# A change to a kernel

A Trainium2 kernel in raw Bass. Each change is traced through the code before it is run; then its result is given, and at the end why.

## The inputs

From the reference program:

~~~python
kernel_name = 'mk_prb_d1_jaxref_r4_42e5b3'
~~~

The reference program's inputs, by name, type and shape:

~~~text
L0_attn_x: float32 [8, 512, 256]
L0_attn_in_proj_w: float32 [512, 256]
L0_attn_in_proj_b: float32 [512]
L0_attn_conv_w: float32 [256, 1, 4]
L0_attn_conv_b: float32 [256]
L0_attn_bc_w: float32 [32, 256]
L0_attn_bc_b: float32 [32]
L0_attn_dt_w: float32 [256, 256]
L0_attn_dt_b: float32 [256]
L0_attn_A_log: float32 [256, 16]
L0_attn_D: float32 [256]
L0_attn_out_w: float32 [256, 256]
L0_attn_out_b: float32 [256]
L0_attn_ln_g: float32 [256]
L0_attn_ln_b: float32 [256]
L0_ffn_rw1: float32 [256, 256]
L0_ffn_rb1: float32 [256]
L0_ffn_rw2: float32 [256, 8]
L0_ffn_rb2: float32 [8]
L0_ffn_we1: float32 [8, 256, 1024]
L0_ffn_be1: float32 [8, 1024]
L0_ffn_we2: float32 [8, 1024, 256]
L0_ffn_be2: float32 [8, 256]
~~~

## The kernel

This version passes the check below. Parts that the changes do not touch are left out, as marked.

~~~python
from contextlib import ExitStack
import concourse.bass as bass
from concourse import mybir
from concourse.alu_op_type import AluOpType as ALU
ACT = mybir.ActivationFunctionType
AX = mybir.AxisListType
F32 = mybir.dt.float32
BF16 = mybir.dt.bfloat16
I32 = mybir.dt.int32
P = 128
B, L, D = 8, 512, 256
KD = D // P
NST, TAPS = 16, 4
E, H, TOPK = 8, 1024, 2
KH = H // P
TOK = B * L
TT = TOK // P
TB = L // P
EPS = 1e-5
MT = TOPK * TOK // P + E - 1
STEPS = 9
assert STEPS * B - 1 == MT
MC = MT + 3
PARTS = 96
BW = H + D
# ... lines 26 to 36 stand in the diff
def build(nc, x, cols, rows, wmix, wroute, brows, we1, we2, consts, constb, out):
    ctx = ExitStack()
    with ctx:
        def sb(name, shape, dt=F32):
            return ctx.enter_context(nc.sbuf_tensor(name, shape, dt))
# ... lines 42 to 51 stand in the diff
        wm = sb("wm", [P, KD, NW])
        col = sb("col", [P, NCOL])
        aneg = col[:, C_AL:C_AL + KD * NST].rearrange("p (k n) -> p k n", k=KD)
        gam = sb("gam", [P, D])
# ... lines 56 to 63 stand in the diff
        wslot = sb("wslot", [P, MC])
        stat = sb("stat", [P, TB, 6])
        mv = sb("mv", [P, TB, 2])
        rstd = sb("rstd", [P, TB])
        ring = sb("ring", [P, RING, KD, L])
        da = sb("da", [P, DECAYS, KD, L])
        xx = sb("xx", [P, 2, KD, L])
# ... lines 71 to 84 stand in the diff
        rt_i = sb("rt_i", [P, TB], I32)
        scrap = sb("scrap", [P, 4])
        rt_t = sb("rt_t", [P, TB])
        RSQ = 12
# ... lines 89 to 110 left out
        def flat(a):
            return a.rearrange("p k l -> p (k l)")
# ... lines 113 to 116 left out
        mv1 = head[:, 6 * TT:8 * TT].rearrange("p (t s) -> p t s", s=2)
# ... lines 118 to 126 stand in the diff
        rv = [gs, dtt]
        wr = th[:, 0:KD * 264].rearrange("p (k n) -> p k n", k=KD)
# ... lines 129 to 146 left out
        s_const_stage2 = sem("s_const_stage2")
# ... lines 148 to 157 left out
        with nc.Block() as block:
# ... lines 159 to 189 left out
                def statistics(n):
                    if n % 2 == 0:
                        dve.wait_ge(s_x[n // 2], 16)
                    for t in range(n * TB, n * TB + TB):
                        dve.bn_stats(stat1[:, t, :], xall[:, t, :]).then_inc(s_stats, 1)
                    dve.wait_ge(s_stats, n * TB + TB)
                    for t in range(n * TB, n * TB + TB):
                        dve.bn_aggr(mv1[:, t, :], stat1[:, t, :]).then_inc(s_meanvar, 1)
                def invert(piece):
                    at = slice(piece * 2 * TB, (piece + 1) * 2 * TB)
                    dve.wait_ge(s_meanvar, (piece + 1) * 2 * TB)
                    rsqrt(dve, rstd1[:, at], mv1[:, at, 1], ti1[:, at], tf1[:, at], s_rsqrt, piece * RSQ)
# ... lines 202 to 267 left out
            def _(act):
# ... lines 269 to 271 left out
                act.dma_start(gam[:, :], rows[0:D].partition_broadcast(P)).then_inc(s_const_rows, 16)
                act.dma_start(rowb, rows[D:2 * D + E].partition_broadcast(P)).then_inc(s_const_rows, 16)
# ... lines 274 to 280 stand in the diff
                        act.wait_ge(s_turned, h * 4 + 2 * q + k + 1)
                        act.activation(xtb[q][:, k, :], psum[f"up{k}"][:, :], ACT.Copy).then_inc(s_xt_copied, 1)
# ... lines 283 to 310 left out
        lg, rank, beats, top0, top1, incl, slot, tmp, nslot = et[:9]
# ... lines 312 to 314 left out
        both = th[:, P:2 * P].bitcast(BF16)
# ... lines 316 to 322 left out
        CH = 8
# ... lines 324 to 332 left out
        s_counts = sem("s_counts")
# ... lines 334 to 340 left out
        s_sum = sem("s_sum")
        s_scanned = sem("s_scanned")
# ... lines 343 to 345 left out
        s_xtok = sem("s_xtok")
        s_fr_ready = sem("s_fr_ready")
        s_fr_read = sem("s_fr_read")
        s_tap0 = sem("s_tap0")
# ... lines 350 to 367 stand in the diff
        s_ln_stats = sem("s_ln_stats")
# ... lines 369 to 381 left out
        CT = KD * (TAPS - 1)
# ... lines 383 to 400 stand in the diff
                    sync.dma_start(xtok[:, :, :], xn_v[b]).then_inc(s_xtok, 16)
# ... lines 402 to 410 left out
                def load_w1(b, i):
                    j, q = b * STEPS + i, i % WBUF
                    e = sync.value_load(te_i[0:1, bass.ds(j, 1)], min_val=0, max_val=E - 1)
                    if positive(b) or i >= WBUF:
# ... lines 415 to 435 stand in the diff
                    pool.wait_ge(s_tables, 2)
                    if j > 0:
                        pool.wait_ge(s_x_turned, j)
                    pool.indirect_dma_start(xg[:, :], None, xn_d[:, :],
                                            bass.IndirectOffsetOnAxis(ap=gid[:, j:j + 1], axis=0)).then_inc(s_gathered, 16)
# ... lines 441 to 447 stand in the diff
                                            bounds_check=TOK - 1, oob_is_err=False,
                                            compute_op=ALU.add).then_inc(s_scattered, 16)
                def add_state(b, i, r):
# ... lines 451 to 453 left out
# ... lines 454 to 460 stand in the diff
                    pool.tensor_tensor(xtok[:, :, :], xtok[:, :, :],
                                       gam[:, :].unsqueeze(1).to_broadcast([P, TB, D]), ALU.mult).then_inc(s_ln_scaled, 1)
# ... lines 463 to 466 left out
                def step(b, i, prev=None, last=False):
# ... lines 468 to 472 left out
                    if not (last and i == STEPS - 1):
# ... lines 474 to 480 stand in the diff
                pool.wait_ge(s_const_rows, 48)
                n = [0]
                def link(ins):
                    n[0] += 1
                    ins.then_inc(s_bias_step, 1)
                    pool.wait_ge(s_bias_step, n[0])
# ... lines 487 to 516 left out
# ... lines 517 to 531 stand in the diff
                pool.wait_ge(s_out_rows, 16 * 2 * B)
            @block.scalar
            def _(act):
# ... lines 535 to 549 left out
                def gate_in(b, m, f):
                    if positive(b) and m == 0:
                        act.wait_ge(s_y_gated, b)
                    act.wait_ge(s_fr_ready, f + 1)
                    act.activation(gs[:, m, :], psum["fr"][:, :], ACT.Silu,
                                   bias=col[:, C_INB + KD + m:C_INB + KD + m + 1]).then_inc(s_fr_read, 1)
                def conv_act(b):
                    act.wait_ge(s_taps, (b + 1) * CT)
# ... lines 558 to 579 stand in the diff
                                   bias=col[:, C_DTB + m:C_DTB + m + 1]).then_inc(s_fr_read, 1)
                def exp_dt(b):
                    act.wait_ge(s_softplus, b * 4 + 2)
                    act.activation(sp[:, :, :], sp[:, :, :], ACT.Exp, scale=-1.0).then_inc(s_softplus, 1)
                def ln_dt(b):
# ... lines 585 to 592 stand in the diff
                    for m in range(KD):
                        act.activation(y[:, m, :], xc[:, m, :], ACT.Copy, scale=col[:, C_D + m:C_D + m + 1]).then_inc(s_y_start, 1)
                def decay(b, i, r):
# ... lines 596 to 627 left out
                def normalise(b):
                    act.wait_ge(s_ln_shift, b + 1)
# ... lines 630 to 669 stand in the diff
# ... lines 670 to 680 left out
# ... lines 681 to 700 stand in the diff
                dve.wait_ge(s_a, 1)
                dve.tensor_scalar(aneg, aneg, -1.0, None, ALU.mult).then_inc(s_a, 1)
                dve.wait_ge(s_pad, 1)
                def tap(b, m, t):
# ... lines 705 to 708 left out
# ... lines 709 to 728 stand in the diff
                    dve.wait_ge(s_softplus, b * 4 + 4)
                    dve.scalar_tensor_tensor(dtt[:, :, :], xsv, 0.0, sp[:, :, :], ALU.max, ALU.add).then_inc(s_dt, 1)
# ... lines 731 to 779 stand in the diff
                    dve.wait_ge(s_a, 2)
                    dve.wait_ge(s_ln_stats, counted)
                    for j in range(TB):
                        dve.bn_aggr(mv[:, j, :], stat[:, j, :]).then_inc(s_ln_meanvar, 1)
                def invert(b, n):
                    if n == 0:
                        dve.wait_ge(s_ln_meanvar, b * TB + TB)
                    rsqrt_part(dve, n, rstd[:, :], mv[:, :, 1], rt_i[:, :], rt_t[:, :], s_ln_rsqrt, b * RSQ)
                def shift(b):
# ... lines 789 to 832 stand in the diff
                    ins.then_inc(s_link, 1)
                    dve.wait_ge(s_link, steps[0])
# ... lines 835 to 863 left out
                dve.tensor_tensor(l01[:, 0:TT], af[:, TT:2 * TT], af[:, 0:TT], ALU.subtract).then_inc(s_diff, 1)
                for m in range(KD):
# ... lines 866 to 872 stand in the diff
                link(dve.tensor_tensor(tmp, cnt.unsqueeze(2).to_broadcast([P, E, TT]),
# ... lines 874 to 876 left out
# ... lines 877 to 883 stand in the diff
                    link(dve.tensor_reduce(slotf[:, k * TT:(k + 1) * TT], tmp.rearrange("p e t -> p t e"), AX.X, ALU.add))
# ... lines 885 to 896 left out
                def one_hot(i, q, first=False):
# ... lines 898 to 908 left out
                    if q == 0:
                        dve.wait_ge(s_tile_onehot, i * 2 + 1)
                        dve.tensor_tensor(ov[q][:, :, 0, :], oa[q],
                                          idv[:, bass.ts(i * 2, CH)].unsqueeze(2).to_broadcast([P, CH, MC]),
                                          ALU.mult).then_inc(s_ids_in[0], 1)
                for q in range(2):
# ... lines 915 to 922 stand in the diff
                big = nslot_big.rearrange("p (c e) -> p c e", e=E)
# ... lines 924 to 930 left out
                dve.tensor_copy(wslot[:, :], psum["up0"][:, MC:2 * MC]).then_inc(s_tables, 1)
# ... lines 932 to 954 stand in the diff
                dve.wait_ge(s_ln_rsqrt, B * RSQ)
# ... lines 956 to 962 left out
            def _(pe):
                def project(at, rows_out, f, src):
                    if positive(f):
                        pe.wait_ge(s_fr_read, f)
                    for k in range(KD):
                        mm = pe.matmul(psum["fr"][0:rows_out, :], wm[:, k, at:at + rows_out], src[:, k, :],
                                       start=(k == 0), stop=(k == KD - 1))
                    mm.then_inc(s_fr_ready, 1)
                def proj_in(b, m, f):
                    if m == 0:
                        pe.wait_ge(s_xnt, b * 16 + 16)
# ... lines 974 to 1011 stand in the diff
                        pe.wait_ge(s_hidden, j * 2 - 1)
                    for k in range(KD):
                        mm = pe.transpose(tr_x[:, k * P:(k + 1) * P], xg[:, k * P:(k + 1) * P], ident[:, :])
                    mm.then_inc(s_x_turned, 1)
                def expert(j):
                    return pe.value_load(te_i[0:1, bass.ds(j, 1)], min_val=0, max_val=E - 1)
# ... lines 1018 to 1034 left out
                def down(j, e, half):
# ... lines 1036 to 1043 left out
                    for k in range(half * KH // 2, (half + 1) * KH // 2):
# ... lines 1045 to 1091 stand in the diff
                def chunk(i, q, first, last):
# ... lines 1093 to 1112 left out
                for h in range(2):
# ... lines 1114 to 1130 stand in the diff
    import ml_dtypes
# ... lines 1132 to 1135 left out
    def by_part(v):
# ... lines 1137 to 1144 stand in the diff
    brows[E, H:BW] = a["attn_out_b"]
    lay = {
        "x": a["attn_x"].reshape(TOK, D),
        "cols": np.concatenate([by_part(a["attn_in_proj_b"]), a["attn_conv_w"].reshape(KD, P, TAPS).transpose(1, 0, 2).reshape(P, -1),
                                by_part(a["attn_conv_b"]), by_part(a["attn_dt_b"]), by_part(a["attn_D"]),
# ... lines 1150 to 1156 stand in the diff
        "we2": a["ffn_we2"],
# ... lines 1158 to 1162 left out
        np.eye(P, dtype=np.float32), one * p, one * np.arange(MC, dtype=np.float32),
# ... lines 1164 to 1169 left out
    for name in _ORDER:
        v = np.ascontiguousarray(lay[name])
        arrays[f"in_{name}"] = v
        args.append(nc.dram_tensor(f"in_{name}", v.shape, mybir.dt.from_np(v.dtype), kind="ExternalInput").ap())
# ... lines 1174 to 1177 left out
~~~

## The check

Each version is built for the chip and then run in the instruction-level simulator with its race detector on. The run must end, and the outputs must be finite and agree with the reference within bounds. A version can fail by a data race, a semaphore race, a deadlock, NaN or inf, wrong values, a read of memory that it has not written, or a refusal by the build. The simulator fills memory that was never written with NaN and refuses most reads of bytes that still belong to an earlier tile.

## Change 1, to the kernel above

~~~diff
--- before.py
+++ after.py
@@ -26,11 +26,12 @@
 WBUF = 3
 RING = 4
 DECAYS = 4
+REPS = 3
 HBUF = 2
-assert NST % RING == 0
 assert STEPS % WBUF == 0
 C_INB, C_CW, C_CB, C_DTB, C_D, C_AL, C_RB1, C_BCB, NCOL = 0, 4, 12, 14, 16, 18, 50, 52, 53
-W_IN, W_BC, W_DT, W_OUT, NW = 0, 512, 608, 864, 1120
+NBC = 2 * NST
+W_IN, W_BC, W_DT, W_OUT, NW = 0, 512, 544, 800, 1056
 K_ID, K_IOTA, K_J, K_128, K_RST, K_TOK, K_PAD, NK = 0, 128, 256, 256 + MC, 288 + MC, 544 + MC, 576 + MC, 577 + MC
 def held(eng, value):
     return value if isinstance(value, int) else eng.to_reg(value)
@@ -42,10 +43,13 @@
         def sem(name):
             return ctx.enter_context(nc.semaphore(name))
         psum = {n: ctx.enter_context(nc.psum_tensor("ps_" + n, [P, 512], F32))
-                for n in ("up0", "up1", "yx", "bb", "bc", "fr")}
+                for n in ("up0", "up1", "yx", "fr")}
+        u = ctx.enter_context(nc.psum_tensor("ps_u", [P, KD, L], F32))
+        psum["before"], psum["totals"] = u[:, 0, :], u[:, 1, :]
         drive = ctx.enter_context(nc.psum_tensor("ps_drive", [P, KD, L], F32))
         psum["tr0"], psum["tr1"] = drive[:, 0, :], drive[:, 1, :]
         xn_d = nc.dram_tensor("xn_scratch", [TOK, D], F32, kind="Internal").ap()
+        bc_d = nc.dram_tensor("bc_scratch", [B * NST, 2 * L], F32, kind="Internal").ap()
         xnt_d = nc.dram_tensor("xnt_scratch", [B * P, KD * L], F32, kind="Internal").ap()
         w1s = sb("w1s", [P, WBUF, KD, H])
         w2 = sb("w2", [P, E, KH, D])
@@ -56,8 +60,7 @@
         ident = sb("ident", [P, P])
         sel = sb("sel", [PARTS, 32], BF16)
         bpart = sb("bpart", [PARTS, BW], BF16)
-        bcpart = sb("bcpart", [PARTS, L], BF16)
-        bcnext = sb("bcnext", [PARTS, L], BF16)
+        bcs = sb("bcs", [NBC, L])
         te_i = sb("te_i", [P, MC], I32)
         gid = sb("gid", [P, MC], I32)
         sid = sb("sid", [P, MC], I32)
@@ -71,14 +74,15 @@
         xnt, xc = xx[:, 0, :, :], xx[:, 1, :, :]
         gd = sb("gd", [P, 2, KD, L])
         gs, dtt = gd[:, 0, :, :], gd[:, 1, :, :]
-        u = sb("u", [P, KD, L])
         xs = sb("xs", [P, KD, L + TAPS - 1])
         sp = sb("sp", [P, KD, L])
         y = sb("y", [P, KD, L])
         xtok = sb("xtok", [P, TB, D])
         xg = sb("xg", [P, D])
         xgt = sb("xgt", [P, KD, P])
-        th = sb("th", [P, H])
+        rep = sb("rep", [P, REPS, 2, L])
+        kbuf = rep[:, 0, :, :].rearrange("p r l -> p (r l)")
+        th = rep[:, 1, :, :].rearrange("p r l -> p (r l)")
         ht = sb("ht", [P, HBUF, KH, P])
         bup = bpart[:, 0:H].rearrange("p (e c) -> p e c", c=P)
         yo = sb("yo", [P, D])
@@ -118,9 +122,9 @@
         rstd1, tf1 = head[:, 8 * TT:9 * TT], head[:, 9 * TT:10 * TT]
         ti1 = head[:, 10 * TT:11 * TT].bitcast(I32)
         rowb = flat(sp[:, :, :])[:, 384:384 + D + E]
-        ks = flat(u[:, :, :])[:, 0:NK - P]
-        tri = flat(u[:, :, :])[:, NK - P:NK - P + P // 2].bitcast(BF16)
-        ones = flat(u[:, :, :])[:, NK - P // 2:NK].bitcast(BF16)
+        ks = kbuf[:, 0:NK - P]
+        tri = kbuf[:, NK - P:NK - P + P // 2].bitcast(BF16)
+        ones = kbuf[:, NK - P // 2:NK].bitcast(BF16)
         spare = w2.rearrange("p e k d -> p (e k d)")[0:PARTS, (E - 1) * KH * D:(E - 1) * KH * D + BW]
         stage0, stage1 = spare[:, 0:H], spare[:, H:BW]
         xtb = [xnt, xc]
@@ -274,7 +278,7 @@
                 act.dma_start(sel[:, :], constb[0:PARTS, 2 * P:2 * P + 32]).then_inc(s_const_rows, 16)
                 act.dma_start(wm[:, :, :], wmix).then_inc(s_wmix, 16)
                 act.dma_start(ks, consts[:, P:NK]).then_inc(s_const_stage2, 16)
-                act.dma_start(flat(u[:, :, :])[:, NK - P:NK].bitcast(BF16), constb[:, 0:2 * P]).then_inc(s_const_stage2, 16)
+                act.dma_start(kbuf[:, NK - P:NK].bitcast(BF16), constb[:, 0:2 * P]).then_inc(s_const_stage2, 16)
                 def copy_xt(h, q):
                     act.wait_ge(s_xt_stored[q], h * 16)
                     for k in range(KD):
@@ -350,18 +354,13 @@
         s_taps = sem("s_taps")
         s_ln_shift = sem("s_ln_shift")
         s_conv = sem("s_conv")
-        s_bc_parts = sem("s_bc_parts")
-        s_bc_full = sem("s_bc_full")
-        s_bc_taken = sem("s_bc_taken")
+        s_bc_stored = sem("s_bc_stored")
+        s_rep = [sem(f"s_rep{q}") for q in range(REPS)]
         s_softplus = sem("s_softplus")
         s_dt = sem("s_dt")
         s_dtx = sem("s_dtx")
         s_y_start = sem("s_y_start")
         s_y_gated = sem("s_y_gated")
-        s_out1_ready = sem("s_out1_ready")
-        s_out1_read = sem("s_out1_read")
-        s_b_spread = sem("s_b_spread")
-        s_c_spread = sem("s_c_spread")
         s_times_b = sem("s_times_b")
         s_decay = sem("s_decay")
         s_times_c = sem("s_times_c")
@@ -383,18 +382,24 @@
         IN = 8
         NU = NST // IN
         xsv = xs[:, :, TAPS - 1:]
-        bcf = sp[0:PARTS, 1, :]
         yx_y, tr_x = psum["yx"][:, 0:D], psum["up0"][:, 0:D]
-        F_G0, F_G1, F_IN0, F_IN1, F_BC, F_DT0, F_DT1, F_OUT = range(5, 13)
-        FS = 8
-        F_OUT_LAST = F_OUT - 5
+        uses = [("in", 0, 0), ("in", 0, 1), ("bc", 0, 0), ("dt", 0, 0), ("dt", 0, 1)]
+        for b in range(B):
+            if b > 0:
+                uses.append(("out", b - 1, 1))
+            uses += [("gate", b, 0), ("gate", b, 1)]
+            if b < B - 1:
+                uses += [("in", b + 1, 0), ("in", b + 1, 1), ("bc", b + 1, 0), ("dt", b + 1, 0), ("dt", b + 1, 1)]
+            uses.append(("out", b, 0))
+        uses.append(("out", B - 1, 1))
+        front = {use: n for n, use in enumerate(uses)}
         def positive(n):
             return not isinstance(n, int) or n > 0
         with nc.Block() as block:
             @block.sync
             def _(sync):
                 def load_xnt(b):
-                    sync.wait_ge(s_fr_ready, b * FS - FS + F_G1 + 1)
+                    sync.wait_ge(s_fr_ready, front["gate", b - 1, 1] + 1)
                     sync.dma_start(xnt, xnt_v[b]).then_inc(s_xnt, 16)
                 def load_xtok(b):
                     sync.wait_ge(s_out_rows, (b + B) * 16)
@@ -415,21 +420,36 @@
                         sync.wait_ge(s_up_ready, j * 2 - 2 * WBUF + 2)
                     sync.dma_start(w1s[:, q, :, :],
                                    we1[bass.ds(e, 1)].rearrange("o (k p) h -> p (o k) h", p=P)).then_inc(s_w1[q], 16)
-                def batch(b, first=False, last=False):
-                    for i in range(WBUF if first else 0, STEPS - 1 if last else STEPS):
-                        load_w1(b, i)
-                        if i == 4 and not last:
-                            load_xnt(b + 1)
-                        if i == 7 and not first:
-                            load_xtok(b)
+                def store_bc(b):
+                    sync.wait_ge(s_fr_read, front["bc", b, 0] + 1)
+                    sync.dma_start(bc_d.rearrange("(b n) (r l) -> b (n r) l", n=NST, r=2)[b], bcs[:, :]).then_inc(s_bc_stored, 16)
+                def load_rep(g):
+                    if g >= REPS:
+                        sync.wait_ge(s_times_c, g - REPS + 1)
+                    sync.wait_ge(s_bc_stored, (g // NST + 1) * 16)
+                    sync.dma_start(rep[:, g % REPS, :, :].rearrange("p r l -> p (r l)"),
+                                   bc_d[g].partition_broadcast(P)).then_inc(s_rep[g % REPS], 16)
+                store_bc(0)
                 sync.wait_ge(s_tables, 2)
+                for g in range(REPS):
+                    load_rep(g)
                 for i in range(WBUF):
                     load_w1(0, i)
                 sync.dma_start(xtok[:, :, :], xn_v[0]).then_inc(s_xtok, 16)
-                batch(0, first=True)
-                for b in range(1, B - 1):
-                    batch(b)
-                batch(B - 1, last=True)
+                for b in range(B):
+                    for i in range(STEPS):
+                        for r in range(NU if i < IN else 0):
+                            g = b * NST + i * NU + r + REPS
+                            if g < B * NST:
+                                load_rep(g)
+                        if b * STEPS + i + WBUF < MT:
+                            load_w1(b + (i + WBUF) // STEPS, (i + WBUF) % STEPS)
+                        if i == 1 and b < B - 1:
+                            load_xnt(b + 1)
+                        if i == 5 and b < B - 1:
+                            store_bc(b + 1)
+                        if i == 7 and b > 0:
+                            load_xtok(b)
             @block.gpsimd
             def _(pool):
                 def gather(j):
@@ -441,7 +461,7 @@
                 def scatter(s, b, i):
                     if s > 0:
                         pool.wait_ge(s_scattered, s * 16)
-                    if i == 4:
+                    if i == 5:
                         pool.wait_ge(s_out_rows, (b + B) * 16)
                     pool.wait_ge(s_weighed, s + 1)
                     pool.indirect_dma_start(out[:, :], bass.IndirectOffsetOnAxis(ap=sid[:, s:s + 1], axis=0), yo[:, :], None,
@@ -454,7 +474,7 @@
                     if positive(g):
                         pool.wait_ge(s_sum, g)
                     pool.wait_ge(s_times_c, g + 1)
-                    pool.tensor_tensor(y[:, :, :], y[:, :, :], ring[:, (i * NU + r) % RING, :, :],
+                    pool.tensor_tensor(y[:, :, :], y[:, :, :], ring[:, g % RING, :, :],
                                        ALU.add).then_inc(s_sum, 1)
                 def finish(b):
                     pool.wait_ge(s_ln_normed, (b + 1) * TB)
@@ -474,7 +494,7 @@
                         scatter(s, b, i)
                     if i < IN and not (last and i == IN - 1):
                         add_state(b, i, 1)
-                    if i == 3 and prev is not None:
+                    if i == 4 and prev is not None:
                         finish(prev)
                         add_out(prev, s + 1, prev + 1)
                 pool.wait_ge(s_bias_in, 48)
@@ -517,15 +537,9 @@
                 pool.wait_ge(s_tables, 2)
                 for j in range(3):
                     gather(j)
-                for i in range(4):
-                    step(0, i)
-                for b in range(0, B - 1):
-                    for i in range(4, STEPS):
-                        step(b, i)
-                    for i in range(4):
-                        step(b + 1, i, prev=b)
-                for i in range(4, STEPS):
-                    step(B - 1, i, last=True)
+                for b in range(B):
+                    for i in range(STEPS):
+                        step(b, i, prev=b - 1 if b > 0 else None, last=b == B - 1)
                 add_out(B - 1, MT, B - 1 + TB)
                 pool.wait_ge(s_gathered, 16 * MT)
                 pool.wait_ge(s_scattered, 16 * MT)
@@ -558,22 +572,18 @@
                     for m in range(KD):
                         act.activation(xc[:, m, :], xc[:, m, :], ACT.Silu).then_inc(s_conv, 1)
                 def bc_in(b, f):
-                    if positive(b):
+                    act.wait_ge(s_fr_ready, f + 1)
+                    if b > 0:
+                        act.wait_ge(s_bc_stored, b * 16)
+                    act.activation(bcs[:, :], psum["fr"][0:NBC, :], ACT.Identity,
+                                   bias=col[0:NBC, C_BCB:C_BCB + 1]).then_inc(s_fr_read, 1)
+                def dt_in(b, m, f):
+                    act.wait_ge(s_fr_ready, f + 1)
+                    if m == 0 and b > 0:
                         act.wait_ge(s_dt, b)
-                    else:
+                    elif m == 0:
                         act.wait_ge(s_link, 1)
                         act.wait_ge(s_bias_step, 3)
-                    act.wait_ge(s_fr_ready, f + 1)
-                    if positive(b):
-                        act.wait_ge(s_bc_taken, b)
-                    act.activation(bcf, psum["fr"][0:PARTS, :], ACT.Identity,
-                                   bias=col[0:PARTS, C_BCB:C_BCB + 1]).then_inc(s_bc_full, 1)
-                    act.activation(bcnext[:, :], psum["fr"][0:PARTS, :], ACT.Identity,
-                                   bias=col[0:PARTS, C_BCB:C_BCB + 1]).then_inc(s_fr_read, 1)
-                def dt_in(b, m, f):
-                    act.wait_ge(s_fr_ready, f + 1)
-                    if m == 1:
-                        act.wait_ge(s_bc_parts, b * 4 + 4)
                     act.activation(sp[:, m, :], psum["fr"][:, :], ACT.Abs,
                                    bias=col[:, C_DTB + m:C_DTB + m + 1]).then_inc(s_softplus, 1)
                     act.activation(xsv[:, m, :], psum["fr"][:, :], ACT.Identity,
@@ -585,8 +595,8 @@
                     act.wait_ge(s_softplus, b * 4 + 3)
                     act.activation(sp[:, :, :], sp[:, :, :], ACT.Ln, bias=1.0).then_inc(s_softplus, 1)
                 def start_sum(b):
-                    if positive(b):
-                        act.wait_ge(s_out1_read, b)
+                    if b > 0:
+                        act.wait_ge(s_fr_ready, front["out", b - 1, 1] + 1)
                     else:
                         act.wait_ge(s_tables, 2)
                     act.wait_ge(s_conv, (b + 1) * KD)
@@ -630,40 +640,43 @@
                     for j in range(TB):
                         act.activation(xtok[:, j, :], xtok[:, j, :], ACT.Identity, scale=rstd[:, j:j + 1],
                                        bias=rt_t[:, j:j + 1]).then_inc(s_ln_normed, 1)
-                def step(b, i, prev=None, last=False):
-                    s, f = b * STEPS + i, b * FS
-                    prepare = not last
-                    if i < IN:
-                        decay(b, i, 0)
+                def step(b, i):
+                    s = b * STEPS + i
+                    prepare = b < B - 1
+                    if i + 1 < IN:
+                        decay(b, i + 1, 0)
                     if i == 8 and prepare:
                         ln_dt(b + 1)
-                    if not (last and i >= STEPS - 2):
+                    if s + 1 < MT:
                         table_of(ACT.Silu)
                         for h in range(2):
                             hidden(s + 1, h)
                     if i in (0, 1):
-                        gate_in(b, i, f + F_G0 + i)
+                        gate_in(b, i, front["gate", b, i])
+                    if i == 0 and b > 0:
+                        start_sum(b)
                     if i in (2, 3) and prepare:
-                        conv_in(b + 1, i - 2, f + F_IN0 + i - 2)
+                        conv_in(b + 1, i - 2, front["in", b + 1, i - 2])
                     if i == 4 and prepare:
                         conv_act(b + 1)
                     if i == 5 and prepare:
-                        bc_in(b + 1, f + F_BC)
+                        bc_in(b + 1, front["bc", b + 1, 0])
                     if i in (6, 7) and prepare:
-                        dt_in(b + 1, i - 6, f + F_DT0 + i - 6)
+                        dt_in(b + 1, i - 6, front["dt", b + 1, i - 6])
                     table_of(ACT.Exp)
-                    if i < IN:
-                        decay(b, i, 1)
-                    if not (last and i >= STEPS - 3):
+                    if i + 1 < IN:
+                        decay(b, i + 1, 1)
+                    if i == 8 and prepare:
+                        for r in range(NU):
+                            decay(b + 1, 0, r)
+                    if s + 2 < MT:
                         copy_x(s + 2)
-                    if not (last and i == STEPS - 1):
+                    if s < MT:
                         weigh(s)
-                    if i == 2 and prev is not None:
-                        normalise(prev)
+                    if i == 3 and b > 0:
+                        normalise(b - 1)
                     if i == 7 and prepare:
                         exp_dt(b + 1)
-                    if i == 8 and prepare:
-                        start_sum(b + 1)
                 conv_in(0, 0, 0)
                 conv_in(0, 1, 1)
                 act.wait_ge(s_diff, 1)
@@ -681,20 +694,11 @@
                 copy_x(1)
                 table_of(ACT.Exp)
                 act.wait_ge(s_a, 2)
-                for i in range(2):
-                    step(0, i)
-                step(0, 2)
-                for b in range(0, B - 2):
-                    for i in range(3, STEPS):
+                for r in range(NU):
+                    decay(0, 0, r)
+                for b in range(B):
+                    for i in range(STEPS):
                         step(b, i)
-                    for i in range(3):
-                        step(b + 1, i, prev=b)
-                for i in range(3, STEPS):
-                    step(B - 2, i)
-                for i in range(3):
-                    step(B - 1, i, prev=B - 2, last=True)
-                for i in range(3, STEPS):
-                    step(B - 1, i, last=True)
             @block.vector
             def _(dve):
                 dve.memset(xs[:, :, 0:TAPS - 1], 0.0).then_inc(s_pad, 1)
@@ -709,20 +713,6 @@
                     w = C_CW + TAPS * m + t
                     dve.scalar_tensor_tensor(xc[:, m, :], xs[:, m, t:t + L], col[:, w:w + 1], xc[:, m, :],
                                              ALU.mult, ALU.add).then_inc(s_taps, 1)
-                def bc_parts(b, f):
-                    dve.wait_ge(s_bc_full, b + 1)
-                    dve.wait_ge(s_fr_read, f + 1)
-                    dve.tensor_tensor(bcf, bcf, bcnext[:, :], ALU.subtract).then_inc(s_bc_parts, 1)
-                    dve.wait_ge(s_bc_parts, b * 4 + 1)
-                    for r in (1, 2):
-                        dve.tensor_copy(bcnext[32 * r:32 * r + 32, :], bcf[32 * r:32 * r + 32, :]).then_inc(s_bc_parts, 1)
-                    dve.wait_ge(s_bc_parts, b * 4 + 3)
-                    dve.tensor_tensor(bcnext[64:96, :], bcf[64:96, :], bcnext[64:96, :], ALU.subtract).then_inc(s_bc_parts, 1)
-                def take_bc(b):
-                    if positive(b):
-                        dve.wait_ge(s_c_spread, b * NST)
-                    dve.wait_ge(s_bc_parts, b * 4 + 4)
-                    dve.tensor_copy(bcpart[:, :], bcnext[:, :]).then_inc(s_bc_taken, 1)
                 def inputs(b):
                     if positive(b):
                         dve.wait_ge(s_decay, b * NST * KD)
@@ -731,49 +721,39 @@
                     dve.wait_ge(s_dt, b + 1)
                     dve.wait_ge(s_conv, (b + 1) * KD)
                     dve.tensor_tensor(u[:, :, :], xc, dtt[:, :, :], ALU.mult).then_inc(s_dtx, 1)
-                def times_b(b, i, r):
-                    g = b * NST + i * NU + r
-                    if i == 0 and r == 0:
-                        dve.wait_ge(s_dtx, b + 1)
-                    dve.wait_ge(s_b_spread, g + 1)
-                    dve.wait_ge(s_scanned, g + DECAYS)
+                def times_b(g):
+                    if g % NST == 0:
+                        dve.wait_ge(s_dtx, g // NST + 1)
+                    dve.wait_ge(s_rep[g % REPS], (g // REPS + 1) * 16)
+                    if g > 0:
+                        dve.wait_ge(s_times_c, g)
                     dve.tensor_tensor(drive[:, :, :], u[:, :, :],
-                                      psum["bb"][:, :].unsqueeze(1).to_broadcast([P, KD, L]),
-                                      ALU.mult).then_inc(s_times_b, 1)
-                def scan(b, i, r):
-                    g = b * NST + i * NU + r
-                    row = ring[:, (i * NU + r) % RING, :, :]
+                                      rep[:, g % REPS, 0:1, :].to_broadcast([P, KD, L]), ALU.mult).then_inc(s_times_b, 1)
+                def scan(g):
                     dve.wait_ge(s_times_b, g + 1)
                     dve.wait_ge(s_decay, g * 2 + 2)
-                    if positive(b) or i * NU + r >= RING:
+                    states = drive[:, :, :].rearrange("p k l -> p (k l)")
+                    dve.tensor_tensor_scan(states, da[:, g % DECAYS, :, :].rearrange("p k l -> p (k l)"), states, 0.0,
+                                           ALU.mult, ALU.add).then_inc(s_scanned, 1)
+                def times_c(g):
+                    dve.wait_ge(s_scanned, g + DECAYS + 1)
+                    if g >= RING:
                         dve.wait_ge(s_sum, g - RING + 1)
-                    dve.tensor_tensor_scan(row.rearrange("p k l -> p (k l)"),
-                                           da[:, g % DECAYS, :, :].rearrange("p k l -> p (k l)"),
-                                           drive[:, :, :].rearrange("p k l -> p (k l)"), 0.0, ALU.mult,
-                                           ALU.add).then_inc(s_scanned, 1)
-                def times_c(b, i, r):
-                    g = b * NST + i * NU + r
-                    row = ring[:, (i * NU + r) % RING, :, :]
-                    dve.wait_ge(s_scanned, g + DECAYS + 1)
-                    dve.wait_ge(s_c_spread, g + 1)
-                    dve.tensor_tensor(row, row, psum["bc"][:, :].unsqueeze(1).to_broadcast([P, KD, L]),
-                                      ALU.mult).then_inc(s_times_c, 1)
+                    dve.tensor_tensor(ring[:, g % RING, :, :], drive[:, :, :],
+                                      rep[:, g % REPS, 1:2, :].to_broadcast([P, KD, L]), ALU.mult).then_inc(s_times_c, 1)
                 def gated(b):
                     dve.wait_ge(s_sum, (b + 1) * NST)
-                    dve.wait_ge(s_fr_read, b * FS + F_G1 + 1)
+                    dve.wait_ge(s_fr_read, front["gate", b, 1] + 1)
                     dve.tensor_tensor(y[:, :, :], y[:, :, :], gs[:, :, :], ALU.mult).then_inc(s_y_gated, 1)
-                def add_xn(b, f):
-                    dve.wait_ge(s_xtok, b * 16 + 16)
-                    dve.wait_ge(s_fr_ready, f + 1)
-                    dve.tensor_tensor(xtok[:, 0:2, :], xtok[:, 0:2, :],
-                                      psum["fr"][:, :].rearrange("p (j d) -> p j d", j=2), ALU.add).then_inc(s_fr_read, 1)
-                    dve.wait_ge(s_out1_ready, b + 1)
-                    dve.tensor_tensor(xtok[:, 2:4, :], xtok[:, 2:4, :],
-                                      psum["bc"][:, :].rearrange("p (j d) -> p j d", j=2), ALU.add).then_inc(s_out1_read, 1)
-                def statistics(b, j, f):
-                    if j == 0:
-                        dve.wait_ge(s_fr_read, f + 1)
-                        dve.wait_ge(s_out1_read, b + 1)
+                def add_xn(b, half):
+                    if half == 0:
+                        dve.wait_ge(s_xtok, b * 16 + 16)
+                    dve.wait_ge(s_fr_ready, front["out", b, half] + 1)
+                    two = xtok[:, 2 * half:2 * half + 2, :]
+                    dve.tensor_tensor(two, two, psum["fr"][:, :].rearrange("p (j d) -> p j d", j=2), ALU.add).then_inc(s_fr_read, 1)
+                def statistics(b, j):
+                    if j % 2 == 0:
+                        dve.wait_ge(s_fr_read, front["out", b, j // 2] + 1)
                     dve.bn_stats(stat[:, j, :], xtok[:, j, :]).then_inc(s_ln_stats, 1)
                 def mean_var(b):
                     counted = held(dve, b * TB + TB)
@@ -789,44 +769,35 @@
                     dve.wait_ge(s_ln_rsqrt, (b + 1) * RSQ)
                     dve.scalar_tensor_tensor(rt_t[:, :], mv[:, :, 0], -1.0, rstd[:, :], ALU.mult,
                                              ALU.mult).then_inc(s_ln_shift, 1)
-                def between(b, i, k, prev, prepare):
-                    f = b * FS
-                    if i == 0 and prev is not None and k in (0, 1, 5, 6):
-                        statistics(prev, (0, 1, 5, 6).index(k), prev * FS + F_OUT)
-                    if i == 0 and prev is not None and k == 7:
-                        mean_var(prev)
-                    if i == 1 and prev is not None:
-                        invert(prev, k)
-                    if i in (2, 3) and prepare and k >= 5:
+                def between(b, i, k):
+                    last = b - 1
+                    if i == 0 and k == 0 and last >= 0:
+                        gated(last)
+                    if i == 0 and k == 4 and last >= 0:
+                        add_xn(last, 0)
+                    if i == 0 and k == 7 and last >= 0:
+                        add_xn(last, 1)
+                    if i == 1 and k in (4, 5, 6, 7) and last >= 0:
+                        statistics(last, k - 4)
+                    if i == 2 and k == 0 and last >= 0:
+                        mean_var(last)
+                    if i == 2 and last >= 0:
+                        for n in range(RSQ // 8 * k + min(k, RSQ % 8), RSQ // 8 * (k + 1) + min(k + 1, RSQ % 8)):
+                            invert(last, n)
+                    if i == 3 and k == 0 and last >= 0:
+                        shift(last)
+                    if i in (2, 3) and k >= 5 and b < B - 1:
                         tap(b + 1, i - 2, k - 4)
-                def step(b, i, prev=None, last=False):
-                    s, f = b * STEPS + i, b * FS
-                    prepare = not last
-                    if i < IN:
-                        times_b(b, i, 0)
-                        between(b, i, 0, prev, prepare)
-                        scan(b, i, 0)
-                        between(b, i, 1, prev, prepare)
-                        times_c(b, i, 0)
-                        for k in (2, 3, 4):
-                            between(b, i, k, prev, prepare)
-                        times_b(b, i, 1)
-                        between(b, i, 5, prev, prepare)
-                        scan(b, i, 1)
-                        between(b, i, 6, prev, prepare)
-                        times_c(b, i, 1)
-                        between(b, i, 7, prev, prepare)
-                    if i == 1 and prev is not None:
-                        for n in range(8, RSQ):
-                            invert(prev, n)
-                        shift(prev)
-                    if i == 5 and prepare:
-                        bc_parts(b + 1, f + F_BC)
-                    if i == 8 and prepare:
-                        take_bc(b + 1)
-                        inputs(b + 1)
-                        gated(b)
-                        add_xn(b, f + F_OUT)
+                def step(b, i):
+                    for r in range(NU):
+                        g = b * NST + i * NU + r
+                        times_b(g)
+                        between(b, i, 4 * r)
+                        scan(g)
+                        between(b, i, 4 * r + 1)
+                        times_c(g)
+                        between(b, i, 4 * r + 2)
+                        between(b, i, 4 * r + 3)
                 steps = [0]
                 def link(ins):
                     steps[0] += 1
@@ -866,7 +837,7 @@
                     for t in range(1, TAPS):
                         tap(0, m, t)
                 dve.wait_ge(s_counts, 2)
-                tot = psum["bc"][:, 0:256]
+                tot = psum["totals"][:, 0:256]
                 link(dve.tensor_tensor_scan(incl.rearrange("p e t -> p (e t)"), k_rst, tot, 0.0, ALU.mult, ALU.add))
                 link(dve.tensor_tensor(slot, incl, tot.rearrange("p (e t) -> p e t", e=E), ALU.subtract))
                 link(dve.tensor_copy(cnt, incl[:, :, TT - 1]))
@@ -877,7 +848,7 @@
                 link(dve.tensor_tensor_scan(sinc, unit, nt, 0.0, ALU.mult, ALU.add))
                 link(dve.tensor_tensor(st, sinc, nt, ALU.subtract))
                 link(dve.tensor_scalar(st128, st, float(P), None, ALU.mult))
-                link(dve.tensor_tensor(slot, slot, psum["bb"][:, 0:256].rearrange("p (e t) -> p e t", e=E), ALU.add))
+                link(dve.tensor_tensor(slot, slot, psum["before"][:, 0:256].rearrange("p (e t) -> p e t", e=E), ALU.add))
                 link(dve.tensor_tensor(slot, slot, st128.unsqueeze(2).to_broadcast([P, E, TT]), ALU.add))
                 for k, top in enumerate((top0, top1)):
                     link(dve.tensor_tensor(tmp, top, slot, ALU.mult))
@@ -915,8 +886,6 @@
                     dve.wait_ge(s_xn_stored[q], 16 * B // 2)
                 one_hot(0, 0, True)
                 one_hot(0, 1, True)
-                bc_parts(0, 2)
-                take_bc(0)
                 for i in range(1, NCH // 2):
                     one_hot(i, 0)
                     one_hot(i, 1)
@@ -932,23 +901,18 @@
                 dve.tensor_scalar(gid[:, :], ids, k_pad, float(TOK - 1), ALU.add, ALU.min).then_inc(s_tables, 1)
                 for r in range(DECAYS):
                     dve.memset(da[:, r, :, 0], 0.0).then_inc(s_scanned, 1)
-                inputs(0)
-                for i in range(2):
-                    step(0, i)
-                for b in range(0, B - 1):
-                    for i in range(2, STEPS):
+                for b in range(B):
+                    inputs(b)
+                    for i in range(IN):
                         step(b, i)
-                    for i in range(2):
-                        step(b + 1, i, prev=b)
-                for i in range(2, STEPS - 1):
-                    step(B - 1, i, last=True)
                 dve.wait_ge(s_times_c, B * NST)
                 dve.wait_ge(s_sum, B * NST - 1)
-                dve.tensor_tensor(y[:, :, :], y[:, :, :], ring[:, RING - 1, :, :], ALU.add).then_inc(s_sum, 1)
+                dve.tensor_tensor(y[:, :, :], y[:, :, :], ring[:, (B * NST - 1) % RING, :, :], ALU.add).then_inc(s_sum, 1)
                 gated(B - 1)
-                add_xn(B - 1, (B - 1) * FS + F_OUT_LAST)
-                for j in range(TB):
-                    statistics(B - 1, j, (B - 1) * FS + F_OUT_LAST)
+                for half in range(2):
+                    add_xn(B - 1, half)
+                    for j in range(2):
+                        statistics(B - 1, 2 * half + j)
                 mean_var(B - 1)
                 for n in range(RSQ):
                     invert(B - 1, n)
@@ -974,38 +938,21 @@
                     project(W_IN + m * P, P, f, xnt)
                 def proj_bc(b, f):
                     pe.wait_ge(s_conv, b * KD + KD)
-                    project(W_BC, PARTS, f, xc)
+                    project(W_BC, NBC, f, xc)
                 def proj_dt(m, f):
                     project(W_DT + m * P, P, f, xc)
-                def proj_out(b, f):
+                def proj_out(b, half):
                     pe.wait_ge(s_y_gated, b + 1)
-                    pe.wait_ge(s_fr_read, f)
-                    for o, (bank, ready) in enumerate((("fr", s_fr_ready), ("bc", s_out1_ready))):
-                        for c in range(2):
-                            j = 2 * o + c
-                            dst = psum[bank][:, c * D:(c + 1) * D]
-                            pe.matmul(dst, sel[:, E:E + 1].to_broadcast([PARTS, P]), bpart[:, H:BW],
-                                      start=True, stop=False)
-                            for k in range(KD):
-                                mm = pe.matmul(dst, y[:, k, j * P:(j + 1) * P], wm[:, k, W_OUT:W_OUT + D],
-                                               start=False, stop=(k == KD - 1))
-                        mm.then_inc(ready, 1)
-                def spread_b(b, i, r):
-                    g, n = b * NST + i * NU + r, i * NU + r
-                    if i == 0 and r == 0:
-                        pe.wait_ge(s_bc_taken, b + 1)
-                    if positive(g):
-                        pe.wait_ge(s_times_b, g)
-                    pe.matmul(psum["bb"][:, :], sel[:, n:n + 1].to_broadcast([PARTS, P]), bcpart[:, :],
-                              start=True, stop=True).then_inc(s_b_spread, 1)
-                def spread_c(b, i, r):
-                    g, n = b * NST + i * NU + r, i * NU + r + NST
-                    if positive(g):
-                        pe.wait_ge(s_times_c, g)
-                        if i == 0 and r == 0:
-                            pe.wait_ge(s_out1_read, b)
-                    pe.matmul(psum["bc"][:, :], sel[:, n:n + 1].to_broadcast([PARTS, P]), bcpart[:, :],
-                              start=True, stop=True).then_inc(s_c_spread, 1)
+                    pe.wait_ge(s_fr_read, front["out", b, half])
+                    for c in range(2):
+                        j = 2 * half + c
+                        dst = psum["fr"][:, c * D:(c + 1) * D]
+                        pe.matmul(dst, sel[:, E:E + 1].to_broadcast([PARTS, P]), bpart[:, H:BW],
+                                  start=True, stop=False)
+                        for k in range(KD):
+                            mm = pe.matmul(dst, y[:, k, j * P:(j + 1) * P], wm[:, k, W_OUT:W_OUT + D],
+                                           start=False, stop=(k == KD - 1))
+                    mm.then_inc(s_fr_ready, 1)
                 def turn_x(j):
                     pe.wait_ge(s_gathered, j * 16 + 16)
                     if positive(j):
@@ -1045,47 +992,40 @@
                         mm = pe.matmul(yx_y, ht[:, j % HBUF, k, :], w2[:, bass.ds(e, 1), k, :], start=False, stop=(k == KH - 1))
                     if half == 1:
                         mm.then_inc(s_down_ready, 1)
-                def step(b, i, e, e_next, last=False):
-                    s, f = b * STEPS + i, b * FS
-                    prepare = not last
-                    first_layer = not (last and i >= STEPS - 2)
-                    second_layer = not (last and i == STEPS - 1)
-                    if i < IN:
-                        spread_b(b, i, 0)
-                    if first_layer:
+                def step(b, i, e, e_next):
+                    s = b * STEPS + i
+                    prepare = b < B - 1
+                    if s + 1 < MT:
                         up(b, i + 1, e_next, 0)
-                    if i < IN:
-                        spread_c(b, i, 0)
-                    if i in (0, 1):
-                        proj_in(b, KD + i, f + F_G0 + i)
+                    if i == 0 and b > 0:
+                        proj_out(b - 1, 1)
+                    if i == 1:
+                        proj_in(b, KD + 1, front["gate", b, 1])
                     if i in (2, 3) and prepare:
-                        proj_in(b + 1, i - 2, f + F_IN0 + i - 2)
+                        proj_in(b + 1, i - 2, front["in", b + 1, i - 2])
+                    if i == 5 and prepare:
+                        proj_bc(b + 1, front["bc", b + 1, 0])
                     if i in (6, 7) and prepare:
-                        proj_dt(i - 6, f + F_DT0 + i - 6)
-                    if first_layer:
+                        proj_dt(i - 6, front["dt", b + 1, i - 6])
+                    if s + 1 < MT:
                         up(b, i + 1, e_next, 1)
-                    e_after = None if last and i >= STEPS - 3 else expert(s + 2)
-                    if i == 5 and prepare:
-                        proj_bc(b + 1, f + F_BC)
-                    if second_layer:
+                    e_after = expert(s + 2) if s + 2 < MT else None
+                    if i == 0:
+                        proj_in(b, KD, front["gate", b, 0])
+                    if s < MT:
                         down(s, e, 0)
-                    if i < IN:
-                        spread_b(b, i, 1)
-                    if second_layer:
-                        if not (last and i >= STEPS - 3):
+                        if s + 2 < MT:
                             turn_x(s + 2)
                         down(s, e, 1)
-                    if i < IN:
-                        spread_c(b, i, 1)
                     if i == 8:
-                        proj_out(b, f + (F_OUT_LAST if last else F_OUT))
+                        proj_out(b, 0)
                     return e_next, e_after
                 pe.wait_ge(s_wmix, 16)
                 proj_in(0, 0, 0)
                 proj_in(0, 1, 1)
                 pe.wait_ge(s_both, 1)
-                pe.matmul(psum["bb"][:, 0:256], tri, both, start=True, stop=True).then_inc(s_counts, 1)
-                pe.matmul(psum["bc"][:, 0:256], ones, both, start=True, stop=True).then_inc(s_counts, 1)
+                pe.matmul(psum["before"][:, 0:256], tri, both, start=True, stop=True).then_inc(s_counts, 1)
+                pe.matmul(psum["totals"][:, 0:256], ones, both, start=True, stop=True).then_inc(s_counts, 1)
                 def place(i, q, a, first, last):
                     return pe.matmul(psum["up0"][:, 0:2 * MC], ob[q][:, a, :],
                                      ov[q][:, a, :, :].rearrange("p v c -> p (v c)"), start=first, stop=last)
@@ -1114,17 +1054,10 @@
                     up(0, 0, e, h)
                 turn_x(1)
                 e_next = expert(1)
-                for i in range(2):
-                    e, e_next = step(0, i, e, e_next)
-                for b in range(0, B - 1):
-                    e, e_next = expert(b * STEPS + 2), expert(b * STEPS + 3)
-                    for i in range(2, STEPS):
+                for b in range(B):
+                    for i in range(STEPS):
                         e, e_next = step(b, i, e, e_next)
-                    for i in range(2):
-                        e, e_next = step(b + 1, i, e, e_next)
-                e, e_next = expert((B - 1) * STEPS + 2), expert((B - 1) * STEPS + 3)
-                for i in range(2, STEPS):
-                    e, e_next = step(B - 1, i, e, e_next, last=True)
+                proj_out(B - 1, 1)
     return nc
 _ORDER = ("x", "cols", "rows", "wmix", "wroute", "brows", "we1", "we2", "consts", "constb")
 def kernel(**inputs):
@@ -1137,8 +1070,9 @@
         return v.reshape(-1, P).T
     def rows_of(w):
         return w.reshape(KD, P, -1).transpose(1, 0, 2)
-    bcb = np.concatenate([a["attn_bc_b"]] * 3 + [np.zeros(P - PARTS, np.float32)])
-    bcw = a["attn_bc_w"].T
+    pairs = np.arange(NBC).reshape(2, NST).T.reshape(-1)
+    bcb = np.concatenate([a["attn_bc_b"][pairs], np.zeros(P - NBC, np.float32)])
+    bcw = a["attn_bc_w"][pairs].T
     brows = np.zeros((32, BW), np.float32)
     brows[0:KH, 0:H] = a["ffn_be1"].reshape(E, KH, P).transpose(1, 0, 2).reshape(KH, H)
     brows[0:E, H:BW] = a["ffn_be2"]
@@ -1150,7 +1084,7 @@
                                 a["attn_A_log"].reshape(KD, P, NST).transpose(1, 0, 2).reshape(P, -1),
                                 by_part(a["ffn_rb1"]), by_part(bcb)], axis=1),
         "rows": np.concatenate([a["attn_ln_g"], a["attn_ln_b"], a["ffn_rb2"]]),
-        "wmix": rows_of(np.concatenate([a["attn_in_proj_w"].T, bcw, bcw, bcw, a["attn_dt_w"].T, a["attn_out_w"].T], axis=1)),
+        "wmix": rows_of(np.concatenate([a["attn_in_proj_w"].T, bcw, a["attn_dt_w"].T, a["attn_out_w"].T], axis=1)),
         "wroute": rows_of(np.concatenate([a["ffn_rw1"], a["ffn_rw2"]], axis=1)),
         "brows": brows,
         "we1": a["ffn_we1"],
~~~

### Trace

1. Hunks in order.
- Constants: `REPS = 3`, `NBC = 32`; wmix narrows to 1056 columns.
- PSUM: banks "bb" and "bc" go; `u` [P, 2, 512] takes two banks, with "before" and "totals" as views. DRAM: `bc_d`.
- SBUF: `bcpart`, `bcnext`, `u`, `th` go; `bcs` and `rep` arrive; `kbuf` and `th` become views of rep slots 0 and 1.
- Semaphores: `s_bc_stored` and `s_rep[3]` replace the spread and out1 semaphores. `front` replaces the F_ numbers.
- Sync: `store_bc`, `load_rep`, a new loop. Pool: finish moves to i == 4, scatter's wait to i == 5.
- ACT: `bc_in` writes bcs; decays run one step ahead; `start_sum` moves to i == 0.
- DVE: `drive` is scanned in place, C products go to `ring`, and gating and `add_xn` move into the next batch.
- PE: no spreads; `proj_out` is split in halves through "fr".
- Host: B and C rows are interleaved.

2. Does PSUM fit? up0, up1, yx and fr take four banks, u two and drive two: eight, as before. SBUF grows by 12 + 2 KiB for rep and bcs and drops 4 + 4 + 1 + 1 KiB plus 512 bytes of wm: about +3.5 KiB. The visible large tensors (w2 64, w1s 24, ring 16, da 16, rep 12, wm 8.25, xx, gd and ht 8 each, the rest about 27) make roughly 191 KiB against about 208 KiB. No overflow shows.

3. Are the new operands legal? `inputs` reads SBUF twice and writes PSUM. `times_b` reads u (PSUM) and rep (SBUF). The scan reads da (SBUF) and drive (PSUM), and writes drive at the same positions it reads. `times_c` reads drive and rep. The Trainium skill's PSUM page allows VectorE at most one tensor input in PSUM, and each has at most one; writes are fp32. In `add_state` Pool touches only ring and y, both SBUF. The later users of u and drive are all on DVE, so no bank is shared by two engines there.

4. Does the B/C layout hold? `pairs` is 0,16,1,17,..., so bcs partition 2n is B_n and 2n+1 is C_n. The view `b (n r) l` merges steps 2L and L into 32 rows of 512. Row g of bc_d is then B_n followed by C_n, and the broadcast fills rep[:, g%3, 0] and [.., 1]. `times_b` takes index 0 and `times_c` index 1. The bias has 32 + 96 = 128 entries. The values agree.

5. Are the rep slots protected? g = 0, 1, 2 load after `s_tables` 2, and the gid instruction, which reads `k_pad` from kbuf, carries an s_tables increment. tri, ones and both are consumed before `s_counts` 2, which DVE waited on. For g = 3 the load waits for s_times_c 1, so both readers of slot 0 are done. DVE waits `s_rep[0]` at 32 for g = 3; that slot's DMAs never overlap each other, because each follows the previous user. For g = 16 the load waits s_bc_stored 32. Other users of th sit in left-out lines.

6. Is the `front` count consistent? Numbers: in 0,1; bc 2; dt 3,4; gate 5,6; in 7,8; bc 9; dt 10,11; out(0,0) 12; out(0,1) 13; gate(1,0) 14. PE issues proj_out(0,0) at step 8, then in step (1,0) proj_out(0,1) before gate(1,0). Batch 7 has gates, out(7,0), then out(7,1) after the loop. Each projection waits s_fr_read at its own number, so mixed ACT and DVE increments are serialized.

7. Does the batch boundary deadlock? PE at (b,8) waits s_y_gated b+1. DVE gives it after `inputs(b+1)` and `times_b(16b+16)`. `inputs` needs ln_dt(b+1), which ACT runs at the start of step 8. rep for 16b+16 was loaded at sync i = 6. `gated` needs s_sum 16(b+1), whose last add is in Pool step 7 and needs ACT's weigh there. ACT's decay(b+1,0,r) at step 8 needs only DVE inputs. Nothing here needs PE's next step.

8. Next, PE step (b+1,0): proj_out(b,1) waits for add_xn(b,0), at k = 4 on DVE. That needs times_c(16b+16), with s_sum at 16b+13, already met, and scan 0's decay, also issued in step 8. add_xn(b,1) needs scan 16b+17, whose decay is already issued too. ACT then reaches gate_in and start_sum, and Pool resumes; DVE first needs the new y at times_c(16b+20), later. The chain is acyclic.

9. Can sync's single queue jam? At i = 1, load_xnt waits for gate(b,1), while DVE has rep through 16b+6; PE's step 1 needs no more. At i = 5, store_bc(b+1) waits for ACT's step 5, with rep through 16b+14 loaded. At i = 7, load_xtok waits for Pool's step 4, which needs ACT's normalise in step 3 and DVE's shift at i = 3. All are earlier. w1 for j = s+3 waits for up of s only. The last w1 is j = 70.

10. The removed wait on s_scanned in times_b: is the da memset ordered before scan 0? `scan` waits s_times_b 1 and s_decay 2. The memsets precede times_b on DVE, whose queue the skill's PSUM page calls strict FIFO, but its VectorE page warns that the drain does not make read-after-write safe. times_b(0)'s completion follows four memsets, inputs' two waited instructions and itself, so s_dt and s_times_b come from later instructions of the same pipe. The body of decay, which may wait on s_scanned too, is left out. A small doubt remains.

11. drive reuse: times_b(g) waits s_times_c g, scan waits times_b, times_c waits s_scanned g+5 = scan g with the four memsets counted. ring[g%4] waits s_sum g-3, the add of g-4. Sound.

12. sp, xs, y and bcs: dt_in(b) waits s_dt b before overwriting sp and xsv; at b = 0 it waits s_link and s_bias_step for rowb. bcs waits s_bc_stored 16b. start_sum(b) waits for out(b-1,1), the last PE reader of y. bc_parts used to delay dt_in(0,1) as well; rowb's readers stay covered, though other aliases on sp are left out.

13. Layer norm spread: at i = 2 the slices are k+min(k,4), covering 0..11 once. Statistics at i = 1 wait for each half. Shift is at i = 3, normalise at ACT step 3, finish at Pool step 4. The counts match, and load_xtok comes after add_out.

14. Weighing: no fault was established. The riskiest new access is the DMA into rep, closed by `sync.wait_ge(s_times_c, g - REPS + 1)`. The residual risks are the memset ordering and unseen aliases of th. The forecast is a pass.

Verdict before the run: it passes the check (chance of passing: 77 in 100).

### Result

The version passed the check. It also gave the right result on a Trainium2 chip.

## Why change 1 passed

A near version deadlocked:

~~~text
DeadlockException: Deadlock detected!
simulate(): machine quiescent with 44 timeline(s) still parked — deadlock:
  core 0 I-2414: parked on SemWait { wait: SyncWait { sync_type: semaphore, id: 164, ant_name: Some("s_y_start"), wait_mode: sem_ge_imm, wait_value: Some(4), wait_reg: None }, receive_overhead_ns: 8 }
  core 0 I-3674: parked on SemWait { wait: SyncWait { sync_type: semaphore, id: 177, ant_name: Some("s_up_ready"), wait_mode: sem_ge_imm, wait_value: Some(22), wait_reg: None }, receive_overhead_ns: 8 }
[cut]
~~~

From that version to this one:

~~~diff
--- before.py
+++ after.py
@@ -644,6 +644,6 @@
                     s = b * STEPS + i
                     prepare = b < B - 1
-                    if i < IN:
-                        decay(b, i, 0)
+                    if i + 1 < IN:
+                        decay(b, i + 1, 0)
                     if i == 8 and prepare:
                         ln_dt(b + 1)
@@ -665,6 +665,9 @@
                         dt_in(b + 1, i - 6, front["dt", b + 1, i - 6])
                     table_of(ACT.Exp)
-                    if i < IN:
-                        decay(b, i, 1)
+                    if i + 1 < IN:
+                        decay(b, i + 1, 1)
+                    if i == 8 and prepare:
+                        for r in range(NU):
+                            decay(b + 1, 0, r)
                     if s + 2 < MT:
                         copy_x(s + 2)
@@ -692,4 +695,6 @@
                 table_of(ACT.Exp)
                 act.wait_ge(s_a, 2)
+                for r in range(NU):
+                    decay(0, 0, r)
                 for b in range(B):
                     for i in range(STEPS):
@@ -767,9 +772,9 @@
                 def between(b, i, k):
                     last = b - 1
-                    if i == 0 and k == 1 and last >= 0:
+                    if i == 0 and k == 0 and last >= 0:
                         gated(last)
+                    if i == 0 and k == 4 and last >= 0:
+                        add_xn(last, 0)
                     if i == 0 and k == 7 and last >= 0:
-                        add_xn(last, 0)
-                    if i == 1 and k == 2 and last >= 0:
                         add_xn(last, 1)
                     if i == 1 and k in (4, 5, 6, 7) and last >= 0:
~~~

The batch boundary is the easiest place to break. In ACT step (1,0), `hidden(10, 1)` needs the second half of `up`. PE issues that half behind `proj_out(0, 1)`, which waits for `s_fr_read` 13, that is, for DVE's `add_xn(0, 0)`.

In the near version that call stood at k == 7, behind `scan(17)`. The scan needs `decay(1, 0, 1)`, which ACT issued only after `hidden`: a ring of ACT, PE, DVE and ACT. The message fits. `s_up_ready` 22 is likely ACT at `hidden(10, 1)`, since sync would already be parked in `load_rep(20)` on `s_times_c` 18. `s_y_start` 4 is likely Pool, waiting for batch 1's `start_sum`, which sits behind it.

Here `decay(b + 1, 0, r)` is issued in step 8, and later decays run one step ahead, so a scan never waits on an ACT instruction behind the `hidden` calls of its own step; the decays it needs were issued a step earlier. `add_xn(last, 0)` at k == 4 also precedes `scan(17)`. That move alone would not do (not run): gate(1,0) needs `s_fr_read` 14 from `add_xn(last, 1)`, still behind `scan(17)`, and `gate_in` would precede `decay(1, 0, 1)`. The rule comes from the code: each queue runs in order, and the waits must form no cycle.

The trace in hindsight. Steps 7 and 8 decided it: decays of the next batch in step 8, `add_xn(b,0)` at k = 4, and "The chain is acyclic". Step 8 left out the link the near version hung on, `up`'s second half queued behind `proj_out(b, 1)`, and did not mention `times_b(16b+17)` ahead of k = 4; neither changes the finding. Step 14 ranked the rep DMA as riskiest, though the boundary was closer to failure. Steps 5, 10 and 12 left doubts on unprinted lines: users of `th`, the body of `decay`, aliases on `sp`. Step 7's claim about what `decay` needs rested on that body too. The clean run under the race detector settles these for the simulator; the chip run gave the right result.

To carry over. When work is moved across a batch boundary on several in-order queues, follow each new wait to its producer and check that nothing ahead of that producer on its queue needs something the waiting queue issues later, operand by operand for scans fed by another engine.
